# A change to a kernel

A Trainium2 kernel in raw Bass. Each change is traced through the code before it is run; then its result is given, and at the end why.

## The inputs

The reference program's inputs, by name, type and shape:

~~~text
x: float32 [8, 512, 256]
cond_1024: float32 [8, 256]
mask_BxS_bk1: bool [8, 512]
L0_cond_Wq: float32 [256, 256]
L0_cond_bq: float32 [256]
L0_cond_Wk: float32 [256, 256]
L0_cond_bk: float32 [256]
L0_cond_Wv: float32 [256, 256]
L0_cond_bv: float32 [256]
L0_cond_Wo: float32 [256, 256]
L0_cond_bo: float32 [256]
L0_cond_Wln1: float32 [256, 512]
L0_cond_bln1: float32 [512]
L0_cond_Wln2: float32 [256, 512]
L0_cond_bln2: float32 [512]
L0_cond_W1: float32 [256, 1024]
L0_cond_b1: float32 [1024]
L0_cond_W2: float32 [1024, 256]
L0_cond_b2: float32 [256]
L1_cond_W_mod: float32 [256, 1536]
L1_cond_b_mod: float32 [1536]
L1_cond_W_qkv: float32 [256, 3072]
L1_cond_W_out: float32 [1024, 256]
L1_cond_b_out: float32 [256]
L1_cond_W1: float32 [256, 1024]
L1_cond_b1: float32 [1024]
L1_cond_W2: float32 [1024, 256]
L1_cond_b2: float32 [256]
L2_cond_qkv_w: float32 [768, 256]
L2_cond_qkv_b: float32 [768]
L2_cond_proj_w: float32 [256, 256]
L2_cond_proj_b: float32 [256]
L2_cond_fc1_w: float32 [1024, 256]
L2_cond_fc1_b: float32 [1024]
L2_cond_fc2_w: float32 [256, 1024]
L2_cond_fc2_b: float32 [256]
L2_cond_ada_w: float32 [1536, 256]
L2_cond_ada_b: float32 [1536]
L3_cond_norm1_w: float32 [256]
L3_cond_norm1_b: float32 [256]
L3_cond_norm2_w: float32 [256]
L3_cond_norm2_b: float32 [256]
L3_cond_adaln1_W: float32 [256, 768]
L3_cond_adaln1_b: float32 [768]
L3_cond_adaln2_W: float32 [256, 768]
L3_cond_adaln2_b: float32 [768]
L3_cond_in_proj_W: float32 [256, 1024]
L3_cond_conv_w: float32 [512, 1, 4]
L3_cond_conv_b: float32 [512]
L3_cond_x_proj_W: float32 [512, 80]
L3_cond_dt_proj_W: float32 [16, 512]
L3_cond_dt_proj_b: float32 [512]
L3_cond_A_log: float32 [512, 32]
L3_cond_Dp: float32 [512]
L3_cond_out_proj_W: float32 [512, 256]
L3_cond_w1: float32 [256, 384]
L3_cond_w2: float32 [256, 384]
L3_cond_w3: float32 [384, 256]
~~~

## The kernel

This version passes the check below. Parts that the changes do not touch are left out, as marked.

~~~python
import concourse.bass as bass
from concourse import mybir
import math
from contextlib import ExitStack
from dataclasses import dataclass
FP32 = mybir.dt.float32
FP32R = mybir.dt.float32r
BF16 = mybir.dt.bfloat16
U8 = mybir.dt.uint8
ALU = mybir.AluOpType
ACT = mybir.ActivationFunctionType
AX = mybir.AxisListType
P = 128
B, T, D = 8, 512, 256
KEPT = 2
# ... lines 16 to 18 left out
GH = 4
# ... lines 20 to 25 left out
HD = 16
# ... lines 27 to 29 left out
DI = 2 * D
IC = DI // P
NS = 32
DTR = D // 16
NJ = 2
HB = P // NJ
DTL = NS
# ... lines 37 to 41 left out
class Semaphores:
# ... lines 43 to 47 left out
        self.each, self.batch = dict(each), 0
        self.lacking = dict(lacking)
    def __getitem__(self, name):
        return self.of[name]
# ... lines 52 to 58 stand in the diff
        self.region = {name: n for n, (_, _, names) in enumerate(regions) for name in names.split()}
        self.next = [start for start, _, _ in regions]
        self.end = [end for _, end, _ in regions]
    def __call__(self, name, shape, dt):
# ... lines 63 to 66 left out
        assert self.next[n] <= self.end[n], (self.tag, name, self.next[n], self.end[n])
# ... lines 68 to 71 left out
class First:
    S: object
    load: object
# ... lines 75 to 77 left out
    scaled: object
# ... lines 79 to 81 left out
    scale: int
# ... lines 83 to 110 left out
    def modulate(self, nc, act, c, of):
# ... lines 112 to 114 left out
        nc.scalar.activation(self.hT[:, c, :], of, ACT.Identity, bias=self.cur[:, self.shift + c:self.shift + c + 1],
                             scale=self.cur[:, self.scale + c:self.scale + c + 1]).then_inc(self.S["hT"], 1)
# ... lines 117 to 123 left out
class Norm:
    def __init__(self, sb, S, ident, half, eps):
        self.S, self.ident, self.half, self.eps = S, ident, half, eps
# ... lines 127 to 135 left out
        S = self.S
# ... lines 137 to 141 left out
    def scaled(self, nc, dve, x, n):
        S = self.S
        dve.wait_ge(*S.at("rstd", n + 1))
        if n or S.batch:
            dve.wait_ge(*S.at("hT_filled", DC * n))
        for t in range(TT):
            nc.vector.tensor_scalar(self.xn[:, t, :], x[:, t, :], self.mv[:, n, t, 0:1], self.rs[:, n, t:t + 1],
                                    ALU.subtract, ALU.mult).then_inc(S["xn"], 1)
    def gpsimd(self, nc, pool, n):
        S = self.S
# ... lines 152 to 157 left out
        S = self.S
# ... lines 159 to 164 left out
    def scalar(self, nc, act, n, banks, hT, cur, scale, shift):
        S = self.S
        for c in range(DC):
            act.wait_ge(*S.at("hT_filled", DC * n + c + 1))
            nc.scalar.activation(hT[:, c, :], banks[c], ACT.Identity, bias=cur[:, shift + c:shift + c + 1],
                                 scale=cur[:, scale + c:scale + c + 1]).then_inc(S["hT"], 1)
class NormAhead:
    def __init__(self, norm, consts, sb, hT, mod0, n_mod, scale, shift):
        self.norm, self.x, self.mod, self.hT = norm, consts["x"], consts["mod"], hT
        self.mod0, self.n_mod, self.scale, self.shift = mod0, n_mod, scale, shift
# ... lines 175 to 180 left out
    def scaled(self, nc, dve, b, n):
        self.norm.scaled(nc, dve, self.of(b), n)
# ... lines 183 to 191 left out
    def first(self, nc, banks):
# ... lines 193 to 208 left out
        self.S, self.mod, self.columns = S, mod, columns
        self.rows = sb("gate_rows", [P, len(columns), D], FP32)
        self.dram = nc.dram_tensor(f"{tag}_gates_dram", (B, len(columns), D), FP32, kind="Internal").ap()
# ... lines 212 to 223 left out
def residual(nc, dve, S, banks, bias, gate, tmp, x_b, n, filled):
    steps = (bias is not None) + (gate is not None) + 1
# ... lines 226 to 237 left out
    dve.wait_ge(*S.at("res", 2 * steps * (n + 1)))
AHEAD_AT = 5
def mlp_tensor(nc, pe, S, banks, hT, w1, w2, g, norm, ahead=None):
# ... lines 241 to 255 left out
    for t in range(TT):
# ... lines 257 to 259 left out
        if t % 2:
            last.then_inc(S["down_filled"], 1)
# ... lines 262 to 267 left out
class Modulation:
    FIRST, REST = range(0, MOD1), range(MOD1, MODS)
    def __init__(self, nc, consts, io, sb, banks):
# ... lines 271 to 280 left out
        sem = nc.alloc_semaphore
# ... lines 282 to 372 left out
def narrow_attention_layer(nc, consts, io, tag, mod0, eps, masked, spill, pool_of, regions):
# ... lines 374 to 398 left out
    if True:
        sb = Arena(nc, tag, regions)
# ... lines 401 to 424 left out
        scratch = nc.dram_tensor(f"{tag}_parts_dram", (DC, 2, P, SPLIT, T), BF16, kind="Internal").ap()
# ... lines 426 to 431 left out
        S = Semaphores(pool_of, LN_SEMS + [
            "load", "ones", "ones_in", "late", "cur", "gate_out", "gate_rows", "qk_filled", "v_filled", "qk", "part1", "rest", "part2",
            "part3", "v", "parts_out0", "parts_out1", "parts_out2", "parts_out3", "stacks0", "stacks1", "valid_in",
            "mask_in", "max_filled", "max_taken", "max_high", "max_low", "max_turned", "max_rows", "st_filled",
            "exp", "av", "oT", "turned", "rec", "normed", "oT_norm", "y_filled", "res", "up_filled", "gelu",
            "down_filled", "mlp_out", "mlp_res"], {
# ... lines 438 to 451 left out
        LOADS, LATE = 6, 5 + 2 * GH
        def load(sp):
            for to, of in ((wq, "wq"), (wk, "wk"), (wv, "wv")):
                sp.dma_start(to[:, :, :], io[tag + of].rearrange("(c p) n -> p c n", p=P)).then_inc(S["load"], 16)
            sp.dma_start(bqk[:, 0:DC], io[tag + "bq"]).then_inc(S["load"], 16)
            sp.dma_start(bqk[:, DC:2 * DC], io[tag + "bk"]).then_inc(S["load"], 16)
            sp.dma_start(bv[:, :], io[tag + "bv"].unsqueeze(0).broadcast_to([P, D])).then_inc(S["load"], 16)
        def late_sync(sp):
            for to, of in ((w1, "w1"), (w2, "w2")):
                sp.dma_start(to[:, :, :], io[tag + of].rearrange("(c p) n -> p c n", p=P)).then_inc(S["late"], 16)
            for to, of in ((bo, "bo"), (b2, "b2")):
                sp.dma_start(to[:, :], io[tag + of].unsqueeze(0).broadcast_to([P, D])).then_inc(S["late"], 16)
            sp.dma_start(b1[:, :], io[tag + "b1"]).then_inc(S["late"], 16)
# ... lines 465 to 467 left out
            for j in range(GH):
                for k in range(2):
                    row = (2 * j + k) * HD
                    sp.dma_start(wo[row:row + HD, :, :], wo_v[j, k]).then_inc(S["late"], 16)
        def valid_sync(sp, b):
            if masked:
                sp.dma_start(pm[:, :], io["valid"][bass.ds(b, 1), :].broadcast_to([P, T])).then_inc(S["valid_in"], 16)
# ... lines 475 to 602 left out
        def first_tensor_project(pe):
            pe.wait_ge(*S.at("load", 16 * LOADS))
# ... lines 605 to 621 left out
        def first_vector_stats(dve):
            dve.wait_ge(*S.at("load", 16 * LOADS))
# ... lines 624 to 658 left out
        first = First(
# ... lines 660 to 861 left out
        def scalar_batch(act, b, F):
# ... lines 863 to 866 left out
            for n in range(0, TILES, 2):
# ... lines 868 to 870 left out
                nc.scalar.activation(probs[:, n % SLOTS:n % SLOTS + 2, :], pair(n), ACT.Exp,
                                     scale=float(HD) ** -0.5).then_inc(S["exp"], 1)
# ... lines 873 to 905 left out
            if more:
                for k in range(2):
                    act.wait_ge(*S.at("down_filled", k + 1))
# ... lines 909 to 912 left out
        def tensor_batch(pe, b, F):
# ... lines 914 to 959 left out
            if b == 0:
                pe.wait_ge(*S.at("late", 16 * LATE))
# ... lines 962 to 1008 left out
            for t in range(TT):
                for j in range(MC):
# ... lines 1011 to 1013 left out
                    if t % 2 and j == MC - 1:
                        last.then_inc(S["down_filled"], 1)
# ... lines 1016 to 1056 left out
def wide_attention_layer(nc, consts, io, tag, mod0, eps, pool_of, regions):
# ... lines 1058 to 1060 left out
    PAIRS = H // 2
    UNITS = PAIRS * TT
# ... lines 1063 to 1066 left out
    LEAD_PAIRS = 2
# ... lines 1068 to 1073 left out
    if True:
        sb = Arena(nc, tag, regions)
# ... lines 1076 to 1092 left out
        S = Semaphores(pool_of, LN_SEMS + [
            "load", "late", "cur", "gate_out", "gate_rows", "proj_filled", "proj", "st_filled", "neg_max", "exp", "rec",
            "normed", "tr_filled0", "tr_filled1", "probs_T0", "probs_T1", "av", "oT", "y_filled", "res", "up_filled",
            "gelu", "down_filled"], {
            "cur_ahead": 1, "stats": 2 * TT, "aggr": 2 * TT, "var_eps": 2, "rstd": 2, "xn": 2 * TT, "hT_filled": 2 * DC,
            "hT": 2 * DC, "cur": 1, "gate_rows": 16, "proj_filled": PROJ, "proj": PROJ,
# ... lines 1099 to 1106 left out
        QK, TR, PV, PROJ_BANK = 0, 4, 6, 7
        UP_BANKS = (2, 3, 4, 5)
        def load(sp):
            for to, of in ((wq, "wq"), (wk, "wk"), (wv, "wv")):
                sp.dma_start(to[:, :, :], io[tag + of].rearrange("(c p) n -> p c n", p=P)).then_inc(S["load"], 16)
        def late_sync(sp):
            for to, of in ((wo, "wo"), (w1, "w1"), (w2, "w2")):
                sp.dma_start(to[:, :, :], io[tag + of].rearrange("(c p) n -> p c n", p=P)).then_inc(S["late"], 16)
            for to, of in ((bo, "bo"), (b2, "b2")):
                sp.dma_start(to[:, :], io[tag + of].unsqueeze(0).broadcast_to([P, D])).then_inc(S["late"], 16)
            sp.dma_start(b1[:, :], io[tag + "b1"]).then_inc(S["late"], 16)
        def project(pair, which, to):
# ... lines 1119 to 1123 left out
            else:
                both = slice(pair // 2 * 2 * P, (pair // 2 + 1) * 2 * P)
# ... lines 1126 to 1147 left out
        def take_max(u):
            both = psum[:, QK + 2 * (u % 2):QK + 2 * (u % 2) + 2, :]
# ... lines 1150 to 1163 left out
        def first_tensor_project(pe):
            pe.wait_ge(*S.at("load", 16 * 3))
# ... lines 1166 to 1193 left out
        first = First(
# ... lines 1195 to 1199 left out
        pair_of = lambda m: (m // 3 + LEAD_PAIRS) % PAIRS
# ... lines 1201 to 1284 left out
        def scalar_batch(act, b, F):
# ... lines 1286 to 1295 left out
            for u in range(UNITS):
# ... lines 1297 to 1309 left out
                if u in AHEAD_AT_UNIT and more:
# ... lines 1311 to 1313 left out
                    nc.scalar.activation(hT[:, c, :], bank[PROJ_BANK], ACT.Identity,
                                         bias=ahead.cur[:, shift1 + c:shift1 + c + 1],
                                         scale=ahead.cur[:, scale1 + c:scale1 + c + 1]).then_inc(S["hT"], 1)
# ... lines 1317 to 1342 left out
        def tensor_batch(pe, b, F):
# ... lines 1344 to 1405 left out
            for u in range(0, UNITS, 2):
                both = (u, u + 1)
# ... lines 1408 to 1424 left out
            if b == 0:
                pe.wait_ge(*S.at("late", 16 * 6))
# ... lines 1427 to 1476 left out
            for t in range(TT):
                for j in range(MC):
# ... lines 1479 to 1481 left out
                    if t % 2 and j == MC - 1:
                        last.then_inc(S["down_filled"], 1)
# ... lines 1484 to 1518 left out
        return first, body
def mamba_layer(nc, consts, io, tag, mod0, eps, spilled, store, store_half, pool_of, regions):
    ident, ones, mod, x = consts["ident"], consts["ones"], consts["mod"], consts["x"]
    shift1, scale1, gate1, shift2, scale2, gate2 = (k * DC for k in range(6))
    n_mod = 6 * DC
    PAD = TAPS - 1
# ... lines 1525 to 1535 stand in the diff
    pool_scaled = lambda groups: sum(pool_ops(k) for k in range(2, min(groups + 1, 2 * GROUPS))) \
        + (pool_ops(0) + pool_ops(1) if groups == UNITS // IC else 0)
# ... lines 1538 to 1544 stand in the diff
    ROWS = DTL + 2 * NS
    dt_rows = (slice(0, DTL), slice(2 * NS, 2 * NS + DTL))
    c_rows = (slice(DTL, DTL + NS), slice(0, NS))
    b_rows = (slice(DTL + NS, DTL + 2 * NS), slice(NS, 2 * NS))
# ... lines 1549 to 1556 stand in the diff
        xpw = sb("xproj", [P, IC, DTL + ROWS], FP32)
        dtw = sb("dtw", [ROWS, DI], FP32)
        wout = sb("wout", [P, IC, D], FP32)
        w1, w2 = sb("w1", [P, DC, HID], FP32), sb("w2", [P, DC, HID], FP32)
# ... lines 1561 to 1563 left out
        a_neg = sb("a_neg", [P, GROUPS, IC, 2], FP32)
# ... lines 1565 to 1568 left out
        dtx_T = sb("dtx_T", [P, 2, TT, DI], FP32)
        b_T = sb("b_T", [P, 2, TT, NS], FP32)
        dt_rep = sb("dt_rep", [P, 2, IC, 2, T], FP32)
        mid_st, mid_mv = sb("mid_stats", [P, TT, 6], FP32), sb("mid_mean_var", [P, TT, 2], FP32)
        mid_ve, mid_rs, mid_bias = (sb(n, [P, TT], FP32) for n in ("mid_var_eps", "mid_rstd", "mid_bias"))
        S = Semaphores(pool_of, LN_SEMS + [
            "zeroed", "load", "load_a", "a_neg", "gather", "late", "cur", "gate_out", "gate_rows", "pads", "in_filled", "in_taken", "tap0", "taps", "xs",
            "dc_filled", "dc", "bT_filled", "bT", "c_out", "dt_filled", "dt", "y_first", "y_init", "dtx",
            "dtxT_filled", "dtxT_fwd", "dtxT_back", "zero", "c_rep", "dtxB", "dtxB_pool", "dtxB_vec", "decay", "bx_filled", "scan",
            "hc", "hc_last", "norm_bias", "mlp_add", "y_sum", "y_added", "gated", "y_filled", "res", "up_filled", "tanh", "silu", "prod",
            "down_filled"], {
            "cur_ahead": 1, "stats": 2 * TT, "aggr": 2 * TT, "var_eps": 2, "rstd": 2, "xn": 2 * TT, "hT_filled": 2 * DC,
# ... lines 1581 to 1588 stand in the diff
        s_spill, s_out, x_dram = spilled
        s_dt_rep = [nc.alloc_semaphore(f"{tag}_dt_rep{c}") for c in range(IC)]
        PER_CHUNK = 16 * 2 * NJ
        dt_rep_of = lambda b: PER_CHUNK * (b + 1)
        s_dt_back = nc.alloc_semaphore(f"{tag}_dt_back")
# ... lines 1594 to 1604 left out
        c_dram = nc.dram_tensor(f"{tag}_c_dram", (2, NS, T), FP32, kind="Internal").ap()
# ... lines 1606 to 1608 left out
        dc = sb("dt_and_c", [ROWS, 2, T], FP32)
        gates = Gates(nc, tag, sb, S, mod, [mod0 + gate1, mod0 + gate2])
        tmp = sb("res_tmp", [P, 2, 2, D], FP32)
        x_slot = lambda b: x[:, b % KEPT, :, :]
        hT_mlp = x[:, KEPT + 3, :, :].rearrange("p (c u) d -> p c (u d)", c=DC)
        mlp_tmp = x[:, KEPT + 3, :, :].rearrange("p (k u) d -> p k u d", k=2)
        hid = x[:, KEPT + 4:KEPT + 6, :, :].rearrange("p b t d -> p (b t d)")[:, 0:HC * T].rearrange("p (j t) -> p j t", t=T)
        xp = sb("x_padded", [P, IC, T + 2 * PAD], FP32)
# ... lines 1617 to 1623 stand in the diff
        hc_rest = sb("hc", [P, HCS - 3, 2, T], FP32)
        def hc_of(i):
            n = i % HCS
            if n >= 3:
                return hc_rest[:, n - 3, :, :]
            return x[:, KEPT + n, :, :].rearrange("p (s u) d -> p s (u d)", s=2)
        def zero_gpsimd(pool):
            nc.gpsimd.memset(xpw[:, :, :], 0.0).then_inc(S["zeroed"], 1)
            nc.gpsimd.memset(dtw[:, :], 0.0).then_inc(S["zeroed"], 1)
        def load(sp):
            sp.dma_start(win[:, :, :], io[tag + "win"].rearrange("(c p) n -> p c n", p=P)).then_inc(S["load"], 16)
            sp.dma_start(cw[:, :, :], io[tag + "conv_w"].rearrange("(c p) k -> p c k", p=P)).then_inc(S["load"], 16)
            sp.dma_start(cb[:, :], io[tag + "conv_b"]).then_inc(S["load"], 16)
            xpv = io[tag + "xp"].rearrange("(c p) n -> p c n", p=P)
            sp.wait_ge(*S.at("zeroed", 2))
            sp.dma_start(xpw[:, :, c_rows[0]], xpv[:, :, DTR + NS:DTR + 2 * NS]).then_inc(S["load"], 16)
            sp.dma_start(xpw[:, :, b_rows[0]], xpv[:, :, DTR:DTR + NS]).then_inc(S["load"], 16)
            for w, col in ((0, 0), (1, ROWS)):
                sp.dma_start(xpw[:, :, col:col + DTR], xpv[:, :, 0:DTR]).then_inc(S["load"], 16)
                sp.dma_start(dtw[dt_rows[w].start:dt_rows[w].start + DTR, :], io[tag + "dtw"]).then_inc(S["load"], 16)
        LOADS = 9
        def late_sync(sp):
            for to, of in ((wout, "wout"), (w1, "w1"), (w2, "w2"), (w3, "w3")):
                sp.dma_start(to[:, :, :], io[tag + of].rearrange("(c p) n -> p c n", p=P)).then_inc(S["late"], 16)
# ... lines 1648 to 1650 left out
        def negative_a(act):
            act.wait_ge(*S.at("load_a", 48))
            nc.scalar.activation(a_neg[:, :, :, :], a_neg[:, :, :, :], ACT.Exp).then_inc(S["a_neg"], 1)
            act.wait_ge(*S.at("a_neg", 1))
            nc.scalar.activation(a_neg[:, :, :, :], a_neg[:, :, :, :], ACT.Copy, scale=-1.0).then_inc(S["a_neg"], 1)
# ... lines 1656 to 1663 stand in the diff
                nc.scalar.activation(dtx_B[:, (k + 1) % 2, t, :, j, :],
                                     dtx_T[:, w, t, :].rearrange("p (b d) -> p b d", d=HB), ACT.Copy,
                                     scale=b_T[:, w, t, NJ * g + j:NJ * g + j + 1]).then_inc(S["dtxB"], 1)
        def scale_last(k, ops):
            w, g, _ = split(k * IC)
            for op in ops:
                t, j = op // NJ, op % NJ
                nc.gpsimd.tensor_scalar(dtx_B[:, (k + 1) % 2, t, :, j, :],
                                        dtx_T[:, w, t, :].rearrange("p (b d) -> p b d", d=HB),
                                        b_T[:, w, t, NJ * g + j:NJ * g + j + 1], 1.0,
                                        ALU.mult, ALU.mult).then_inc(S["dtxB_pool"], 1)
        def scale_first(dve):
            w, g, _ = split(0)
            for op in range(VEC_OPS):
                t, j = op // NJ, op % NJ
                nc.vector.tensor_scalar(dtx_B[:, 1, t, :, j, :], dtx_T[:, w, t, :].rearrange("p (b d) -> p b d", d=HB),
                                        b_T[:, w, t, NJ * g + j:NJ * g + j + 1], None,
                                        ALU.mult).then_inc(S["dtxB_vec"], 1)
# ... lines 1682 to 1689 stand in the diff
            k, c = i // IC, i % IC
            for s in range(2):
                for t in range(TT):
# ... lines 1693 to 1695 left out
            last.then_inc(S["bx_filled"], 1)
        def between_sync(sp):
# ... lines 1698 to 1700 left out
            for c in range(IC):
                sp.wait_ge(*S.at("dt", c + 1))
                for s in range(2):
                    for j in range(NJ):
                        sp.dma_start(dt_rep[half(j), 0, c, s, :], dt_all[half(s), c, 0, :]).then_inc(s_dt_rep[c], 16)
            sp.wait_ge(*S.at("c_out", 32))
        def back_sync(sp):
            for c in range(IC):
                for s in range(2):
                    for j in range(NJ):
                        sp.dma_start(dt_rep[half(j), 1, c, s, :], dt_all[half(s), c, 1, :]).then_inc(s_dt_back, 16)
# ... lines 1712 to 1753 left out
        def tail_scalar(act):
# ... lines 1755 to 1757 left out
            def take_rows(k):
                for c in range(DC):
                    act.wait_ge(*S.at("hT_filled", DC * k + c + 1))
                    nc.scalar.activation(hT_mlp[:, c, cols(k)], bank[c][:, cols(k)], ACT.Identity,
                                         bias=cur[:, shift2 + c:shift2 + c + 1],
                                         scale=cur[:, scale2 + c:scale2 + c + 1]).then_inc(S["hT"], 1)
# ... lines 1764 to 1774 left out
        def tail_tensor(pe):
# ... lines 1776 to 1801 left out
            for k in range(2):
# ... lines 1803 to 1808 left out
                last.then_inc(S["down_filled"], 1)
        def between_gpsimd(pool, end, begin):
# ... lines 1811 to 1813 left out
            if begin and end:
                pool.wait_ge(*S.at("scan", UNITS))
                pads(pool)
            if end:
                norm.gpsimd(nc, pool, 1 if begin else 0)
            if begin:
                pool.wait_ge(*S.at("taps", 2 * (TAPS - 1) * IC))
# ... lines 1821 to 1828 stand in the diff
            dve.wait_ge(*S.at("pads", 2))
            for c in chunks:
                for j in range(1, TAPS):
# ... lines 1832 to 1839 left out
        def between_vector(dve, x_end, nxt, gate):
            end, begin = x_end is not None, nxt < B
            if begin and end:
# ... lines 1843 to 1848 left out
            elif end:
# ... lines 1850 to 1858 left out
            def take_back(c):
                dve.wait_ge(*S.at("dtxT_filled", 2 * c + 2))
                nc.vector.tensor_copy(dtx_T[:, 1, :, c * P:(c + 1) * P],
                                      dtxT_bank(c, 1).rearrange("p (t d) -> p t d", t=TT)).then_inc(S["dtxT_back"], 1)
# ... lines 1863 to 1867 left out
            if end:
# ... lines 1869 to 1874 left out
            if end:
                norm.scaled(nc, dve, x_end, 1)
            y_init(2)
            y_init(3)
            if end:
# ... lines 1880 to 1895 left out
            dve.wait_ge(*S.at("dtxT_fwd", IC))
# ... lines 1897 to 1904 left out
        def take_x(act, banks, scanned=False):
            act.wait_ge(*S.at("pads", 2))
            for c in range(IC):
# ... lines 1908 to 1913 left out
                for w in range(2):
                    src = xp[:, c, 0:T] if w == 0 else xp[:, c, T + 2 * PAD - 1:2 * PAD - 1:-1]
                    nc.scalar.activation(xs[:, c, w, :], src, ACT.Identity, bias=cb[:, c:c + 1],
                                         scale=cw[:, c, 0:1]).then_inc(S["tap0"], 1)
        def between_scalar(act, end, begin, nxt):
# ... lines 1919 to 1922 left out
            elif end:
# ... lines 1924 to 1928 left out
            def y_first(c):
                act.wait_ge(*S.at("xs", 2 * (c + 1)))
                if end:
                    act.wait_ge(*S.at("gated", c + 1))
                nc.scalar.activation(y[:, c, :], xs[:, c, 0, :], ACT.Copy,
                                     scale=dp[:, c:c + 1]).then_inc(S["y_first"], 1)
# ... lines 1935 to 1942 left out
            def take_forward(c):
                act.wait_ge(*S.at("dtxT_filled", 2 * c + 1))
                nc.scalar.activation(dtx_T[:, 0, :, c * P:(c + 1) * P],
                                     dtxT_bank(c, 0).rearrange("p (t d) -> p t d", t=TT),
                                     ACT.Copy).then_inc(S["dtxT_fwd"], 1)
# ... lines 1948 to 1959 left out
            for w in range(2):
                act.wait_ge(*S.at("dc_filled", w + 1))
                nc.scalar.activation(dc[:, w, :], bank[DC_BANKS[w]][0:ROWS, :], ACT.Copy).then_inc(S["dc"], 1)
# ... lines 1963 to 1966 left out
            if not end:
                negative_a(act)
            first_decay(act, 0, nxt)
            take_forward(2)
            take_forward(3)
# ... lines 1972 to 1977 stand in the diff
                first_decay(act, i, nxt)
            if end:
                tanh_up(act, 0, 0)
        def tanh_up(act, j, behind):
            act.wait_ge(*S.at("up_filled", j + 1 - behind))
            nc.scalar.activation(hid[:, j, :], bank[UP_BANKS[j][0]], ACT.Tanh, scale=0.5).then_inc(S["tanh"], 1)
        def first_decay(act, i, b):
            act.wait_ge(s_dt_rep[split(i)[2]], dt_rep_of(b))
# ... lines 1986 to 1993 left out
        def between_tensor(pe, end, begin):
            if end:
# ... lines 1996 to 2002 left out
                        last.then_inc(S["y_filled"], 1)
            if not begin:
                tail_tensor(pe)
                return
            def project_x(c):
                pe.wait_ge(*S.at("xs", 2 * (c + 1)))
                for w in range(2):
                    last = nc.tensor.matmul(bank[DC_BANKS[w]][0:ROWS, :], xpw[:, c, x_cols[w]], xs[:, c, w, :],
                                            start=(c == 0), stop=(c == IC - 1))
                    if c == IC - 1:
                        last.then_inc(S["dc_filled"], 1)
            def project_dt(c):
# ... lines 2015 to 2017 left out
                if c == 2 and end:
# ... lines 2019 to 2021 left out
                for w in range(2):
                    last = nc.tensor.matmul(dt_banks(c)[:, w, :], dtw[dt_rows[w], c * P:(c + 1) * P],
                                            dc[dt_rows[w], w, :], start=True, stop=True)
                last.then_inc(S["dt_filled"], 1)
            def fill_dtx_T(c):
# ... lines 2027 to 2029 left out
                else:
                    pe.wait_ge(*S.at("dtxT_fwd", c - 1))
                    pe.wait_ge(*S.at("dtxT_back", c - 1))
                for w in range(2):
# ... lines 2034 to 2036 left out
                    last.then_inc(S["dtxT_filled"], 1)
            def first_fill(i):
                pe.wait_ge(*S.at("dtxB", scaled(UNITS // IC) if end else OPS - pool_ops(0) - VEC_OPS))
                pe.wait_ge(*S.at("dtxB_pool", pool_scaled(UNITS // IC) - pool_ops(1) if end else pool_ops(0)))
                pe.wait_ge(*S.at("dtxB_vec", VEC_OPS))
# ... lines 2042 to 2047 left out
            if end:
# ... lines 2049 to 2061 left out
            if end:
# ... lines 2063 to 2065 left out
            if end:
                up_half(pe, 0, 1).then_inc(S["up_filled"], 1)
            fill_dtx_T(3)
            if end:
                pe.wait_ge(*S.at("dtxT_fwd", IC))
                pe.wait_ge(*S.at("dtxT_back", IC))
                up_half(pe, 1, 0)
            first_fill(0)
            pe.wait_ge(*S.at("dtxT_fwd", IC))
            pe.wait_ge(*S.at("dtxT_back", IC))
            first_fill(1)
            if end:
# ... lines 2078 to 2086 left out
        def mlp_step(pe, i):
# ... lines 2088 to 2097 left out
            if i == 5:
# ... lines 2099 to 2102 left out
                last.then_inc(S["down_filled"], 1)
                down(pe, 2, 2)
            if i == 6:
                for j in range(HC):
                    last = down(pe, 3, j)
                last.then_inc(S["down_filled"], 1)
        FIRST_BANKS = (7, 6, 0, 1)
        def first_sync(sp):
            sp.dma_start(dtb[:, :], io[tag + "dtb"]).then_inc(S["load_a"], 16)
            sp.dma_start(dp[:, :], io[tag + "dp"]).then_inc(S["load_a"], 16)
            sp.dma_start(a_neg[:, :, :, :].rearrange("p g c s -> p (g c s)"), io[tag + "alog"]).then_inc(S["load_a"], 16)
            between_sync(sp)
        def first_tensor_project(pe):
            pe.wait_ge(*S.at("load", 16 * LOADS))
            pe.wait_ge(*S.at("hT", DC))
            for m in range(IC):
                project_in(pe, m, FIRST_BANKS)
# ... lines 2120 to 2125 left out
        first = First(
            S=S, load=load, sync=first_sync, rstd=lambda pool: norm.gpsimd(nc, pool, 0),
            stats=lambda dve: ahead.stats(nc, dve, 0, 0), scaled=lambda dve: ahead.scaled(nc, dve, 0, 0),
            xn=norm.xn, hT=hT, cur=ahead.cur, scale=scale1, shift=shift1,
# ... lines 2130 to 2135 left out
        def sync_batch(sp, b):
            begin, x_of_b = about(b)
            if S.batch:
                sp.wait_ge(*S.at("dtxT_filled", 0))
            for k in range(UNITS // IC):
# ... lines 2141 to 2148 left out
                w, g, _ = split(k * IC)
                if k >= CS:
                    sp.wait_ge(*S.at("hc", IC * (k - CS + 1)))
                for j in range(NJ):
                    sp.dma_start(c_rep[half(j), k % CS, :],
                                 c_dram[w, NJ * g + j, :].unsqueeze(0).broadcast_to([HB, T]))\
                        .then_inc(S["c_rep"], 16)
                if k == 0:
                    back_sync(sp)
                if k == CS - 1 and b == 0:
                    late_sync(sp)
                    gates.columns_out(sp)
                sp.wait_ge(*S.at("c_rep", 16 * NJ * (k + 1)))
            if begin:
                between_sync(sp)
            else:
                for k in range(2):
                    sp.wait_ge(*S.at("res", 2 * RES_STEPS + RES_STEPS * (k + 1)))
                    store_half(sp, b, k)
        def gpsimd_batch(pool, b):
            begin, x_of_b = about(b)
            for i in range(UNITS - 1):
                k = i // IC + 1
                if i % IC == 0 and 2 <= k < UNITS // IC:
                    pool.wait_ge(*S.at("bx_filled", IC * (k - 1) - FILLED))
                    scale_last(k, (OPS - pool_ops(k),))
                if i % IC == 1 and 2 <= k < UNITS // IC and pool_ops(k) == 2:
                    scale_last(k, (OPS - 1,))
                if i % IC == 0:
                    pool.wait_ge(*S.at("c_rep", 16 * NJ * (i // IC + 1)))
# ... lines 2179 to 2182 left out
                if i in ADD_AT and S.batch:
                    k = ADD_AT.index(i)
                    x_half = x_slot(b - 1)[:, 2 * k:2 * k + 2, :]
# ... lines 2186 to 2191 stand in the diff
                    pool.wait_ge(*S.at("y_sum", i - HCS + 1))
                pool.wait_ge(*S.at("scan", i + 1))
                nc.gpsimd.tensor_tensor(hc_of(i), h[:, i % HS, :, :], c_of(i),
# ... lines 2195 to 2213 left out
            between_gpsimd(pool, True, begin)
        def vector_batch(dve, b):
            begin, x_of_b = about(b)
# ... lines 2217 to 2230 stand in the diff
                nc.vector.tensor_tensor(sz[:, c, :], y_psum[:, c, :], sz[:, c, :], ALU.mult).then_inc(S["gated"], 1)
            for i in range(UNITS):
                scan_unit(i)
                w, g, c = split(i)
                if i in PRODUCTS_AFTER and S.batch:
                    mlp_products(dve, PRODUCTS_AFTER.index(i), HC)
                if i in RESIDUAL_AFTER and S.batch:
                    k = RESIDUAL_AFTER.index(i)
                    dve.wait_ge(*S.at("down_filled", k - 1))
# ... lines 2240 to 2242 left out
                if i == STATS_AFTER and begin:
                    if b + 1 >= KEPT:
                        dve.wait_ge(s_x_in, 16 * (b + 2 - KEPT))
# ... lines 2246 to 2250 left out
                if i == UNITS - 1:
                    dve.wait_ge(*S.at("scan", UNITS))
                    dve.wait_ge(*S.at("c_rep", 16 * NJ * (UNITS // IC)))
                    dve.wait_ge(*S.at("y_sum", UNITS - HCS))
                    nc.vector.tensor_tensor(hc_of(i), h[:, i % HS, :, :], c_of(i),
                                            ALU.mult).then_inc(S["hc_last"], 1)
            between_vector(dve, x_of_b, b + 1, gate)
        def scalar_batch(act, b):
            begin, x_of_b = about(b)
            def scales(q):
                k, c = q // IC, q % IC
                if c == 0 and k >= 2:
# ... lines 2263 to 2287 stand in the diff
            between_scalar(act, True, begin, b + 1)
        def tensor_batch(pe, b):
            begin, x_of_b = about(b)
            def fill(i):
                k, c = i // IC, i % IC
                if c == 0 and k:
                    pe.wait_ge(*S.at("dtxB", scaled(k)))
                    pe.wait_ge(*S.at("dtxB_pool", pool_scaled(k)))
                if i >= 2:
                    pe.wait_ge(*S.at("scan", i - 1))
                fill_bx(i)
            def y_sum(i):
                w, g, c = split(i)
# ... lines 2301 to 2306 left out
                for s in range(2):
                    row = hc_of(i)[:, s, :] if w == 0 else hc_of(i)[:, s, ::-1]
                    last = nc.tensor.matmul(y_psum[half(s), c, :], gather[:, :], row,
                                            start=(w == 0 and g == 0), stop=(w == 1 and g == GROUPS - 1))
# ... lines 2311 to 2316 left out
            for i in range(UNITS):
                if FILLED <= i + 1 < UNITS:
# ... lines 2319 to 2323 left out
                if i == UNITS - 1 and begin:
                    pe.wait_ge(*S.at("scan", UNITS - 1))
# ... lines 2326 to 2337 left out
            if begin:
                pe.wait_ge(*S.at("scan", UNITS))
                project_in(pe, 2)
                project_in(pe, 3)
            if b == 0:
                pe.wait_ge(*S.at("late", 16 * 4))
# ... lines 2344 to 2374 left out
_INPUTS = {
# ... lines 2376 to 2398 left out
    "l3_win": lambda a: a["L3_cond_in_proj_W"], "l3_conv_w": lambda a: a["L3_cond_conv_w"].reshape(DI, TAPS),
# ... lines 2400 to 2407 left out
def _by_group(a_log):
    a = a_log.reshape(IC, 2, HB, NS // NJ, NJ)
    return a.transpose(4, 2, 3, 0, 1).reshape(P, NS // NJ * IC * 2)
# ... lines 2411 to 2415 left out
REGIONS0 = [(BASE, 186528, "wq wk wv wo w1 w2 bqk bv bo b2 b1 cur qk parts q_stack k_stack v_and_ones row_max max_rows probs oT "
                        "max_cols rec o_by_query o_normed"),
            (186528, END, "g res_tmp ln_stats ln_mean_var ln_var_eps ln_rstd ln_xn hT hT_mlp cur_ahead")]
# ... lines 2419 to 2442 left out
REGIONS3 = [
    (51744, 81440, "silu_z y w1 w2 w3 wout"),
    (81440, 81536, "conv_w conv_b"),
    (81536, 93824, "win xproj dtw"),
    (93824, 126592, "dt_rep"),
# ... lines 2448 to 2453 stand in the diff
    (180128, 196512, "dt"),
    (196544, 229312, "dtx_B"),
    (196544, 212928, "res_tmp"),
# ... lines 2457 to 2460 left out
def program(nc, io, out):
    for name, dt, rows in (("valid", FP32, B), ("valid16", BF16, B), ("bar16", BF16, B), ("ones16", BF16, 1)):
        io[name] = nc.dram_tensor(f"{name}_dram", (rows, T), dt, kind="Internal").ap()
    with ExitStack() as ctx:
        sb = lambda n, s, d: ctx.enter_context(nc.sbuf_tensor(n, s, d))
# ... lines 2466 to 2470 left out
        consts["psum"] = ctx.enter_context(nc.psum_tensor("psum", [P, 8, T], FP32))
        s_spill, s_out = nc.alloc_semaphore("spill"), nc.alloc_semaphore("out")
        x_dram = nc.dram_tensor("x_dram", (B, P, TT, D), FP32, kind="Internal").ap()
# ... lines 2474 to 2478 left out
        def store(sp, b):
            sp.dma_start(out[b].rearrange("(t p) d -> p t d", p=P), consts["x"][:, b % KEPT, :, :]).then_inc(s_out, 16)
        def store_half(sp, b, k):
            sp.dma_start(out[b].rearrange("(t p) d -> p t d", p=P)[:, 2 * k:2 * k + 2, :],
                         consts["x"][:, b % KEPT, 2 * k:2 * k + 2, :]).then_inc(s_out, 16)
# ... lines 2484 to 2494 left out
def kernel(**inputs):
# ... lines 2496 to 2501 left out
    for name, lay in _INPUTS.items():
        a = np.ascontiguousarray(lay(given))
        arrays[f"in_{name}"] = a
        io[name] = nc.dram_tensor(f"in_{name}", a.shape, mybir.dt.from_np(a.dtype), kind="ExternalInput").ap()
# ... lines 2506 to 2509 left out
~~~

## The check

Each version is built for the chip and then run in the instruction-level simulator with its race detector on. The run must end, and the outputs must be finite and agree with the reference within bounds. A version can fail by a data race, a semaphore race, a deadlock, NaN or inf, wrong values, a read of memory that it has not written, or a refusal by the build. The simulator fills memory that was never written with NaN and refuses most reads of bytes that still belong to an earlier tile. The race detector takes semaphore waits and drains, with what follows from them, as order. Queue order serves between TensorE's matmuls and transposes, except in the row-tile case below; on another engine it does not order a compute instruction's write after an earlier compute instruction's read, whatever the distance. It also counts as data races, when nothing orders them, two engines on one PSUM bank and 32-partition quadrant, reads included; two matmuls from different row tiles of one tiling mode into one bank and quadrant; and two Pool instructions in which different Q7 cores both read or both write the same 16 partitions, the cores being counted from each operand's start partition. A wait on an engine's compute instruction covers its earlier compute instructions. Most reads of SBUF or PSUM bytes last written under another tensor's name are refused, padding included.

## Change 1, to the kernel above

~~~diff
--- before.py
+++ after.py
@@ -52,7 +52,7 @@
     def at(self, name, n):
         lacking = self.lacking.get(name, 0) if self.batch == B - 1 else 0
         return self.of[name], self.batch * self.each.get(name, 0) - lacking + n
-BASE, END = 51744, 229344
+X_BASE, BASE, END = 16512, 51744, 229344
 class Arena:
     def __init__(self, nc, tag, regions):
         self.nc, self.tag = nc, tag
@@ -1525,11 +1525,16 @@
     GROUPS = NS // NJ
     UNITS = 2 * GROUPS * IC
     OPS = TT * NJ
-    DECAYS, HS, HCS, CS = 3, 3, 7, 4
+    HS, HCS, CS = 3, 7, 4
     PAIRS_AHEAD = 6
+    CYCLE = 2 * IC
+    PAIRED = 2
+    SINGLE = PAIRED * CYCLE
+    DECAYS_AT = {-3: ((0, 0), (0, 1)), -2: ((1, 0),), -1: ((1, 1), (2, 0)), 0: ((2, 1),), 1: ((3, 0),), 2: ((3, 1),)}
+    SCALES_AT = {0: (0, 1), 1: (2, 3), 2: (4, 5, 6), 3: (0, 1, 2), 4: (3, 4, 5, 6)}
     RES_STEPS = 2
     ADDED_AT = tuple(range(4 * IC, 8 * IC, IC))
-    pool_ops = lambda k: {0: 2, 1: 4}.get(k, 1 + k % 2)
+    pool_ops = lambda k: {0: 2, 1: 4}.get(k, 1)
     VEC_OPS = 3
     scaled = lambda groups: sum(OPS - pool_ops(k % (2 * GROUPS)) for k in range(1, groups + 1)) \
         - (VEC_OPS if groups == UNITS // IC else 0)
@@ -1538,7 +1543,9 @@
     PRODUCTS_AFTER, RESIDUAL_AFTER, ADD_AT, STORE_AT, ROWS_FIRST_AT = (0, 1, 4), (6, 7), (8, 9), 3, 10
     BEHIND, CATCH_UP = 7, 80
     FILLED = 2
-    DECAYED = DECAYS - 1
+    DECAYED = 2
+    decayed = lambda i: 2 * (i + 1) if i < SINGLE else 2 * SINGLE + 2 * IC * (i // CYCLE - PAIRED) + 2 * (i % IC + 1)
+    ZEROED, ZEROED_LATE = 4, 1
     STATS_AFTER, BIAS_AFTER, COLUMNS_AFTER, SCALED_AFTER = UNITS // 2, UNITS // 2 + 4, UNITS - 4, UNITS - 4
     CUR_AFTER = UNITS // 4
     SKEW = 2
@@ -1549,8 +1556,7 @@
     x_cols = (slice(0, ROWS), slice(DTL, DTL + ROWS))
     half = lambda k: slice(HB * k, HB * (k + 1))
     def split(i):
-        w, g, c = i // (GROUPS * IC), i // IC % GROUPS, i % IC
-        return w, g, c
+        return i // IC % 2, i // (2 * IC), i % IC
     if True:
         sb = Arena(nc, tag, regions)
         win = sb("win", [P, DC, 2 * DI], FP32)
@@ -1581,8 +1587,8 @@
             "hT": 2 * DC, "cur": 1, "gate_rows": 16, "pads": 2, "in_filled": 2 * IC,
             "in_taken": 2 * IC, "tap0": 2 * IC, "taps": 2 * (TAPS - 1) * IC, "xs": 2 * IC, "dc_filled": 2, "dc": 2,
             "bT_filled": 1, "bT": 1, "c_out": 32, "dt_filled": IC, "dt": IC, "y_first": IC, "y_init": IC, "dtx": IC,
-            "dtxT_filled": 2 * IC, "dtxT_fwd": IC, "dtxT_back": IC, "dtxB_vec": VEC_OPS, "zero": 1, "c_rep": 16 * NJ * UNITS // IC,
-            "dtxB": scaled(UNITS // IC), "dtxB_pool": pool_scaled(UNITS // IC), "decay": 2 * UNITS, "bx_filled": UNITS,
+            "dtxT_filled": 2 * IC, "dtxT_fwd": IC, "dtxT_back": IC, "dtxB_vec": VEC_OPS, "zero": ZEROED + ZEROED_LATE, "c_rep": 16 * NJ * UNITS // IC,
+            "dtxB": scaled(UNITS // IC), "dtxB_pool": pool_scaled(UNITS // IC), "decay": decayed(UNITS - 1), "bx_filled": UNITS,
             "scan": UNITS, "hc": UNITS - 1, "hc_last": 1, "norm_bias": 2, "y_sum": UNITS, "y_added": IC, "gated": IC, "y_filled": 2,
             "res": 2 * RES_STEPS + 2, "mlp_add": 2, "up_filled": HC, "tanh": HC, "silu": HC, "prod": HC, "down_filled": 2})
         s_x_in = nc.alloc_semaphore(f"{tag}_x_in")
@@ -1617,7 +1623,21 @@
         xs = sb("xs", [P, IC, 2, T], FP32)
         dt_all = sb("dt", [P, IC, 2, T], FP32)
         dtx_B = sb("dtx_B", [P, 2, TT, IC * 2, NJ, HB], FP32)
-        decay = sb("decay", [P, DECAYS, 2, T], FP32)
+        decay = sb("decay", [P, IC - 1, 2, T], FP32)
+        room = sb("room", [P, (END - X_BASE) // 4], FP32)
+        X_AT, XN_AT, HT_AT, DECAY_AT, DC_AT = ((at - X_BASE) // 4 for at in (X_BASE, 219648, 223744, 147136, 212928))
+        SLOT = 2 * T
+        fwd_slots = (XN_AT, HT_AT, X_AT + (KEPT + 4) * SLOT, X_AT + (KEPT + 5) * SLOT)
+        back_slots = (DC_AT, DECAY_AT, DECAY_AT + SLOT, DECAY_AT + 2 * SLOT)
+        def slot_of(i):
+            w, g, c = split(i)
+            return back_slots[c] if w or i < SINGLE and c >= 2 else fwd_slots[c]
+        def decay_of(i):
+            return room[:, slot_of(i):slot_of(i) + SLOT]
+        def pair_of(c, s):
+            low, high = sorted((fwd_slots[c], back_slots[c]))
+            both = bass.AP(room[:, :].tensor, low + s * T + 1, [[(END - X_BASE) // 4, P], [high - low, 2], [1, T - 1]])
+            return both, low == fwd_slots[c]
         c_rep = sb("c_rep", [P, CS, T], FP32)
         h_buf = sb("h", [P, HS * 2 * T + SKEW], FP32)
         h = h_buf[:, SKEW:].rearrange("p (r s t) -> p r s t", r=HS, s=2)
@@ -1656,8 +1676,10 @@
             act.wait_ge(*S.at("a_neg", 2))
         def scale_pair(q):
             k, c = q // IC, q % IC
+            scale_ops(k, (2 * c, 2 * c + 1))
+        def scale_ops(k, ops):
             w, g, _ = split(k * IC)
-            for op in (2 * c, 2 * c + 1):
+            for op in ops:
                 if op >= OPS - pool_ops(k) or k == 0 and op < VEC_OPS:
                     continue
                 t, j = op // NJ, op % NJ
@@ -1682,8 +1704,12 @@
         def decay_unit(i):
             w, g, c = split(i)
             for s in range(2):
-                nc.scalar.activation(decay[:, i % DECAYS, s, 1:T], dt_rep[:, w, c, s, 1:T], ACT.Exp,
+                nc.scalar.activation(decay_of(i)[:, s * T + 1:(s + 1) * T], dt_rep[:, w, c, s, 1:T], ACT.Exp,
                                      scale=a_neg[:, g, c, s:s + 1]).then_inc(S["decay"], 1)
+        def decay_pair(g, c, s):
+            both, forward_first = pair_of(c, s)
+            steps = dt_rep[:, :, c, s, 1:T] if forward_first else dt_rep[:, ::-1, c, s, 1:T]
+            nc.scalar.activation(both, steps, ACT.Exp, scale=a_neg[:, g, c, s:s + 1]).then_inc(S["decay"], 1)
         def c_of(i):
             return c_rep[:, i // IC % CS, :].unsqueeze(1).broadcast_to([P, 2, T])
         def fill_bx(i):
@@ -1821,8 +1847,12 @@
                 nc.gpsimd.memset(decay[:, :, :, 0:1], 0.0).then_inc(S["zero"], 1)
                 pool.wait_ge(*S.at("bT", 1))
                 pool.wait_ge(*S.at("dtxT_fwd", IC))
+                pool.wait_ge(*S.at("dtxT_back", IC))
                 pool.wait_ge(*S.at("hT", (2 if end else 1) * DC))
                 pool.wait_ge(*S.at("c_out", 32))
+                for at in (XN_AT, HT_AT, DC_AT):
+                    nc.gpsimd.memset(room[:, at:at + SLOT].rearrange("p (s t) -> p s t", s=2)[:, :, 0:1], 0.0)\
+                        .then_inc(S["zero"], 1)
                 scale_last(0, range(OPS - pool_ops(0), OPS))
                 scale_last(1, range(OPS - pool_ops(1), OPS))
         def convolve(dve, chunks=range(IC)):
@@ -1972,6 +2002,7 @@
             act.wait_ge(*S.at("c_out", 32))
             act.wait_ge(*S.at("bT", 1))
             act.wait_ge(*S.at("dtxT_fwd", IC))
+            act.wait_ge(*S.at("dtxT_back", IC))
             for q in range(IC):
                 scale_pair(q)
             for i in range(1, DECAYED):
@@ -2186,6 +2217,11 @@
                     pool.wait_ge(*S.at("res", k - 1))
                     nc.gpsimd.tensor_tensor(x_half, x_half, mlp_tmp[:, k, :, :], ALU.add).then_inc(S["mlp_add"], 1)
                     pool.wait_ge(*S.at("mlp_add", k - 1))
+                if i == ADD_AT[-1] + 1:
+                    if S.batch:
+                        pool.wait_ge(*S.at("down_filled", 0))
+                    nc.gpsimd.memset(x[:, KEPT + 4:KEPT + 6, :, :].rearrange("p b (s u) d -> p b s (u d)", s=2)[:, :, :, 0:1],
+                                     0.0).then_inc(S["zero"], 1)
                 if i == 0 and b == 0:
                     pool.wait_ge(s_spill, 16 * (B - KEPT))
                 if i >= HCS:
@@ -2217,14 +2253,16 @@
             def scan_unit(i):
                 if i == 0 and S.batch:
                     dve.wait_ge(*S.at("zero", 0))
+                if i == SINGLE:
+                    dve.wait_ge(*S.at("zero", ZEROED_LATE))
                 if i >= FILLED or S.batch:
                     dve.wait_ge(*S.at("bx_filled", i + 1 - FILLED))
                 if i >= DECAYED or S.batch:
-                    dve.wait_ge(*S.at("decay", 2 * (i + 1 - DECAYED)))
+                    dve.wait_ge(*S.at("decay", decayed(i) - 2 * DECAYED))
                 if i >= HS:
                     dve.wait_ge(*S.at("hc", i - HS + 1))
                 both = lambda part: part.rearrange("p s t -> p (s t)")
-                nc.vector.tensor_tensor_scan(both(h[:, i % HS, :, :]), both(decay[:, i % DECAYS, :, :]),
+                nc.vector.tensor_tensor_scan(both(h[:, i % HS, :, :]), decay_of(i),
                                              both(bx_psum(i)), 0.0, ALU.mult, ALU.add).then_inc(S["scan"], 1)
             def gate(c):
                 dve.wait_ge(*S.at("y_sum", UNITS - IC + c + 1))
@@ -2263,25 +2301,42 @@
                     act.wait_ge(*S.at("bx_filled", IC * (k - 1) - FILLED))
                 scale_pair(q)
             def decays(i):
-                if i >= DECAYS:
-                    act.wait_ge(*S.at("scan", i - DECAYS + 1))
+                if i >= IC:
+                    act.wait_ge(*S.at("scan", i - IC + 1))
                 if i < IC:
                     act.wait_ge(s_dt_rep[i], dt_rep_of(b))
-                if i == UNITS // 2:
+                if i == IC:
                     act.wait_ge(s_dt_back, dt_back_of(b))
                 decay_unit(i)
+            def pairs(g, r):
+                for c, s in DECAYS_AT.get(r, ()):
+                    if g == PAIRED and c == 2:
+                        act.wait_ge(*S.at("zero", ZEROED_LATE))
+                    act.wait_ge(*S.at("scan", CYCLE * g + c - IC + 1))
+                    decay_pair(g, c, s)
+            def scales_by_cycle(g, r):
+                k = 2 * g + 1 if r < 3 else 2 * g + 2
+                if r in SCALES_AT and 2 * PAIRED <= k < UNITS // IC:
+                    if SCALES_AT[r][0] == 0:
+                        act.wait_ge(*S.at("bx_filled", IC * (k - 1) - FILLED))
+                    scale_ops(k, SCALES_AT[r])
             for q in range(IC, PAIRS_AHEAD):
                 scales(q)
             for i in range(UNITS):
                 if i in PRODUCTS_AFTER[1:] and S.batch:
                     tanh_up(act, PRODUCTS_AFTER.index(i), HC)
-                if i + DECAYED < UNITS:
+                if i + DECAYED < SINGLE:
                     decays(i + DECAYED)
-                if i + PAIRS_AHEAD < UNITS:
+                if i + PAIRS_AHEAD < SINGLE:
                     scales(i + PAIRS_AHEAD)
+                g, r = (i + 3) // CYCLE, (i + 3) % CYCLE - 3
+                if PAIRED <= g < GROUPS:
+                    pairs(g, r)
+                scales_by_cycle(g, r)
                 if i == SCALED_AFTER and begin:
                     act.wait_ge(*S.at("norm_bias", 2))
                     act.wait_ge(*S.at("bx_filled", UNITS - IC - FILLED))
+                    act.wait_ge(*S.at("scan", UNITS - CYCLE + 1))
                     for t in range(TT):
                         nc.scalar.activation(norm.xn[:, t, :], x_slot(b + 1)[:, t, :], ACT.Identity,
                                              bias=mid_bias[:, t:t + 1], scale=mid_rs[:, t:t + 1]).then_inc(S["xn"], 1)
@@ -2448,6 +2503,7 @@
     (126592, 147104, "c_rep h"),
     (126592, 142976, "xs"),
     (147136, 159424, "decay"),
+    (X_BASE, END, "room"),
     (147136, 159424, "x_padded"),
     (159424, 180128, "dtx_T b_T gate_rows a_neg gather dtb dp cur mid_stats mid_mean_var mid_var_eps mid_rstd mid_bias"),
     (180128, 196512, "hc"),
~~~

### Trace

1. Hunks in the diff's order.
 - `X_BASE` = 16512 is added beside `BASE` and `END`.
 - Constants: `DECAYS` goes, `CYCLE` = 8, `SINGLE` = 16, `DECAYS_AT`, `SCALES_AT`, `pool_ops` 1 for k >= 2, `decayed`, `ZEROED` = 4, `ZEROED_LATE` = 1.
 - `split` now alternates direction per group of four units.
 - Semaphore totals of "zero" and "decay".
 - `decay` gets IC - 1 slots. `room` [P, 53208] FP32 is new, with `slot_of`, `decay_of`, `pair_of`.
 - `scale_ops` is split from `scale_pair`. `decay_unit` writes through `room`; `decay_pair` is new.
 - Pool between batches: a wait on dtxT_back and three memsets in `room`. ScalarE gets the same wait.
 - Pool in the batch: a memset of column 0 in x slots 6 and 7.
 - VectorE: a wait on "zero" at unit 16, a new "decay" count, scan input `decay_of(i)`.
 - ScalarE: `pairs`, `scales_by_cycle`, and a wait on scan before xn.
 - `REGIONS3`: `room` over X_BASE to END.

2. Does `room` fit its region? END - X_BASE = 229344 - 16512 = 212832 bytes, and 53208 * 4 = 212832, a multiple of 32. The three decay slots take 3 * 1024 * 4 = 12288 bytes, exactly 147136 to 159424. Both fit to the byte.

3. Is the paired output a legal operand? Dim 0 steps one row, 53208. The middle step is high - low. XN_AT = 50784, HT_AT = 51808, DC_AT = 49104, DECAY_AT = 32656. With X_AT = 0 the last two forward slots are 6144 and 7168. The differences are 1680, 19152, 27536 and 27536. The Trainium skill's SBUF page says a step of 32768 fails the 16-bit field; all four are below that, and each pattern stays in the row. For c = 0 the low slot is the backward one and `dt_rep[:, ::-1, ...]` reverses to match. Legal.

4. Do the decay counts agree? UNITS = 128. `decayed(15)` = 32; `decayed(16)` = 32 + 0 + 2 = 34, which the two activations of c = 0 supply. `decayed(20)` is 34 too, the pair having filled both directions. `decayed(127)` = 32 + 8 * 13 + 8 = 144. Issued: 16 * 2 + 14 groups * 8 = 144. The body's waits leave out the four increments made before it, as the old `2 * (i + 1 - DECAYED)` did. No mismatch.

5. Do the "zero" counts agree? In the body the late memset gives 1, then the next between phase gives 1 + 3 = 4, total 5. Batch 1, unit 0 waits for 1 * 5 + 0 = 5, which is 1 late plus 4 between. Unit 16 of batch 0 waits for 1. Consistent.

6. Can a decay write overtake a scan still reading the slot? `decays(i)` waits scan i - 3, so unit i - 4 is done. Slots c = 2, 3 repeat every four units before unit 16, so that is enough; c = 0, 1 alternate over eight. For g = 2, c = 0, issued at i = 13, the wait is scan 16 + 0 - 3 = 13, so units 0 to 12 are done; XN was last read by unit 8 and DC by unit 12. For g = 15, c = 3 the wait is scan 120, so unit 119 is done. The xn write at the end waits scan 121, which covers unit 120, the last reader of XN. These reuses are closed.

7. Can the pairs deadlock with the scan? Unit 16 needs the pair that waits scan 13, and unit 19 needs the pair that waits scan 16. Every wait points to a smaller unit. The late memset at Pool i = 10 waits only for the earlier MLP's down_filled, and unit 16 comes after. No cycle in the printed lines. The slots at x 6 and 7 hold `hid`, whose last matmul that wait covers.

8. Who writes the bytes of each scan's decay input, and under which name? The scan of unit 0 reads `decay_of(0)`, all 1024 elements at XN_AT. Elements 1..511 and 513..1023 come from `decay_unit` through `room`. Elements 0 and 512 come from `nc.gpsimd.memset(room[:, at:at + SLOT]...)` for XN_AT, HT_AT and DC_AT. Unit 0 is clean, and so is unit 1 at HT_AT.

9. The same question for unit 2. `split(2)` = (0, 0, 2); with i < SINGLE and c >= 2 `slot_of` gives back_slots[2] = DECAY_AT + 1024 = 33680. `decay_unit` writes `[s * T + 1:(s + 1) * T]`, so elements 0 and 512 are never written through `room` here. Their last writer is `nc.gpsimd.memset(decay[:, :, :, 0:1], 0.0)`, under the name `decay`. Region "decay" and region "room" are separate names in `REGIONS3`. The scan reads the whole slot as `room`, so it reads two columns per partition last written under another tensor's name. Does a later line rewrite them through `room`? The added loop names only XN_AT, HT_AT, DC_AT, so the DECAY_AT slots are left out. The check refuses such a read. Numerically those bytes are 0.0, but the rule is on the name.

10. The late slots repeat it. `memset(x[:, KEPT + 4:KEPT + 6, ...][:, :, :, 0:1])` writes under `x`, and unit 18 (forward, c = 2) reads at 6144 through `room`. This is also refused, but later than unit 2.

11. Do other moved orders hold? `scales_by_cycle` covers ops 0..6 of groups k >= 4 in the body, seven per group, and Pool does one, total 8 = OPS. k = 4 is due at g = 1, r = 3 (i = 11), ops 0 to 2, then ops 3 to 6 at r = 4. Group 5 follows from r = 0 of g = 2. The body of `Arena.__call__` is partly left out, so how it names tensors is not printed; the `name` argument suggests one tensor per name.

12. Weighing: counts, slot reuse and operand forms close. The fault met first is the scan of unit 2 in batch 0, whose column-0 bytes were written as `decay` and are read as `room`. It does not depend on the schedule. The forecast is a refused read of bytes that belong to another tensor.

Verdict before the run: it reads memory that it has not written, or goes out of bounds (chance of passing: 14 in 100).

### Result

The version failed with a data race.

~~~text
RaceCondition: Single-core race (core 0)
WRITE(l3__room_190) without proper synchronization with prior op WRITE(l3__dtx_B_188) which is DVE instruction #3511, but this WRITE is only synchronized with DVE instructions through #3508.
Prior Instruction I-21955 : DVE TensorScalarPtr out=[dt.float32@l3__dtx_B_188_set+5120:[[8192, 128], [128, 8], [1, 64]]] in=[dt.float32@l3__dtx_T_167_set+512:[[4096, 128], [1, 512]], dt.float32@l3__b_T_168_set+32:[[256, 128], [1, 1]]] op0=AluOpType.mult reverse0=False op1=AluOpType.bypass reverse1=False apply_transpose=False is_tensor_scalar_addr=False is_scalar_tensor_tensor=False is_tensor_tensor_scan=False negate_second_output=False  update:S[body1_40]++1
Current Instruction I-19727 :  PL Memset wait:S[body1_27]>=32 out=[dt.float32@l3__room_190_set+50784:[[53208, 128], [512, 2]]] mode=Const constant=0  update:S[body1_36]++1
~~~

## Trying a fix

The prior DVE write is op 2 of `scale_first`: dtx_B starts at byte 196544, so element 5120 is byte 217024, and its eight runs of 256 bytes lie 512 apart. The Pool memset at room element 50784 is byte 219648, inside the sixth run. The added line naming XN_AT, HT_AT and DC_AT set this off: all three slots lie in dtx_B's second half, which holds group 0 and every even group during the scans. A wait would only let decays overwrite live operands. A repair must supply slots outside dtx_B. Three decay slots and x slots 5, 6 and 7 suffice if forward chunks share two, with later scan waits; units below 16 use the three-slot ring. Column 0 must also be written through `room`, which steps 9 and 10 rightly asked.

~~~diff
--- before.py
+++ after.py
@@ -1531,5 +1531,6 @@
     PAIRED = 2
     SINGLE = PAIRED * CYCLE
-    DECAYS_AT = {-3: ((0, 0), (0, 1)), -2: ((1, 0),), -1: ((1, 1), (2, 0)), 0: ((2, 1),), 1: ((3, 0),), 2: ((3, 1),)}
+    RING = 3
+    DECAYS_AT = {-3: ((0, 0), (0, 1)), -2: ((1, 0),), -1: ((1, 1),), 1: ((2, 0), (2, 1)), 2: ((3, 0), (3, 1))}
     SCALES_AT = {0: (0, 1), 1: (2, 3), 2: (4, 5, 6), 3: (0, 1, 2), 4: (3, 4, 5, 6)}
     RES_STEPS = 2
@@ -1546,5 +1547,5 @@
     DECAYED = 2
     decayed = lambda i: 2 * (i + 1) if i < SINGLE else 2 * SINGLE + 2 * IC * (i // CYCLE - PAIRED) + 2 * (i % IC + 1)
-    ZEROED, ZEROED_LATE = 4, 1
+    ZEROED, ZEROED_LATE = 1, 1
     STATS_AFTER, BIAS_AFTER, COLUMNS_AFTER, SCALED_AFTER = UNITS // 2, UNITS // 2 + 4, UNITS - 4, UNITS - 4
     CUR_AFTER = UNITS // 4
@@ -1626,11 +1627,13 @@
         decay = sb("decay", [P, IC - 1, 2, T], FP32)
         room = sb("room", [P, (END - X_BASE) // 4], FP32)
-        X_AT, XN_AT, HT_AT, DECAY_AT, DC_AT = ((at - X_BASE) // 4 for at in (X_BASE, 219648, 223744, 147136, 212928))
+        X_AT, DECAY_AT = ((at - X_BASE) // 4 for at in (X_BASE, 147136))
         SLOT = 2 * T
-        fwd_slots = (XN_AT, HT_AT, X_AT + (KEPT + 4) * SLOT, X_AT + (KEPT + 5) * SLOT)
-        back_slots = (DC_AT, DECAY_AT, DECAY_AT + SLOT, DECAY_AT + 2 * SLOT)
+        fwd_slots = (X_AT + (KEPT + 3) * SLOT, X_AT + (KEPT + 4) * SLOT) * 2
+        back_slots = (X_AT + (KEPT + 5) * SLOT, DECAY_AT + SLOT, DECAY_AT + 2 * SLOT, DECAY_AT)
         def slot_of(i):
             w, g, c = split(i)
-            return back_slots[c] if w or i < SINGLE and c >= 2 else fwd_slots[c]
+            if i < SINGLE:
+                return DECAY_AT + i % RING * SLOT
+            return back_slots[c] if w else fwd_slots[c]
         def decay_of(i):
             return room[:, slot_of(i):slot_of(i) + SLOT]
@@ -1845,5 +1848,6 @@
             if begin:
                 pool.wait_ge(*S.at("taps", 2 * (TAPS - 1) * IC))
-                nc.gpsimd.memset(decay[:, :, :, 0:1], 0.0).then_inc(S["zero"], 1)
+                nc.gpsimd.memset(room[:, DECAY_AT:DECAY_AT + RING * SLOT].rearrange("p (s t) -> p s t", t=T)[:, :, 0:1],
+                                 0.0).then_inc(S["zero"], 1)
                 pool.wait_ge(*S.at("bT", 1))
                 pool.wait_ge(*S.at("dtxT_fwd", IC))
@@ -1851,7 +1855,4 @@
                 pool.wait_ge(*S.at("hT", (2 if end else 1) * DC))
                 pool.wait_ge(*S.at("c_out", 32))
-                for at in (XN_AT, HT_AT, DC_AT):
-                    nc.gpsimd.memset(room[:, at:at + SLOT].rearrange("p (s t) -> p s t", s=2)[:, :, 0:1], 0.0)\
-                        .then_inc(S["zero"], 1)
                 scale_last(0, range(OPS - pool_ops(0), OPS))
                 scale_last(1, range(OPS - pool_ops(1), OPS))
@@ -2221,5 +2222,6 @@
                     if S.batch:
                         pool.wait_ge(*S.at("down_filled", 0))
-                    nc.gpsimd.memset(x[:, KEPT + 4:KEPT + 6, :, :].rearrange("p b (s u) d -> p b s (u d)", s=2)[:, :, :, 0:1],
+                    late_slots = room[:, X_AT + (KEPT + 3) * SLOT:X_AT + (KEPT + 6) * SLOT]
+                    nc.gpsimd.memset(late_slots.rearrange("p (s t) -> p s t", t=T)[:, :, 0:1],
                                      0.0).then_inc(S["zero"], 1)
                 if i == 0 and b == 0:
@@ -2302,6 +2304,6 @@
                 scale_pair(q)
             def decays(i):
-                if i >= IC:
-                    act.wait_ge(*S.at("scan", i - IC + 1))
+                if i >= RING:
+                    act.wait_ge(*S.at("scan", i - RING + 1))
                 if i < IC:
                     act.wait_ge(s_dt_rep[i], dt_rep_of(b))
@@ -2311,7 +2313,7 @@
             def pairs(g, r):
                 for c, s in DECAYS_AT.get(r, ()):
-                    if g == PAIRED and c == 2:
+                    if g == PAIRED and c == 0:
                         act.wait_ge(*S.at("zero", ZEROED_LATE))
-                    act.wait_ge(*S.at("scan", CYCLE * g + c - IC + 1))
+                    act.wait_ge(*S.at("scan", CYCLE * g + c - (IC - 1 if c < 2 else 1)))
                     decay_pair(g, c, s)
             def scales_by_cycle(g, r):
~~~

No decay slot overlaps dtx_B now. Pair steps are 2048, 27536, 29584 and 26512. Chunks 2 and 3 wait until their shared forward slot has been scanned, and chunk 1 of the first pair waits for unit 13, its slot's last ring user. The "zero" total becomes 2, while "decay" stays 144. The risks are an unprinted use of x slot 5, the unprinted base address of x, and an ordering fault in the new unit order that this race hid. Chance of passing: 66 in 100.

The patched version passed the check.

The run confirms that the patched version passes the whole check; it was not run on a chip. The patch cures the fault by moving the slots off `dtx_B`. It keeps the paired exponentials but gives up some run-ahead: chunk 2 shares a forward slot with chunk 0 and chunk 3 with chunk 1, so chunks 2 and 3 wait for later scans, and units below 16 go back to three slots. `act.wait_ge(*S.at("scan", UNITS - CYCLE + 1))` before xn now guards no slot and could go. The renamed column-0 memsets were not tested alone.

## Why change 1 failed

The rule is the check's: two engines' writes to the same bytes need a wait between them, and bytes whose contents are still to be read must not be overwritten until those reads are done. The Trainium skill's overview calls unsynchronised concurrent access to the same memory a real hazard, so the kernel would be unsafe on a chip too. Before the change, `decay` lay at bytes 147136 to 159424, apart from `dtx_B`.

The trace in hindsight. Step 8 went wrong: "Unit 0 is clean, and so is unit 1 at HT_AT." It asked only under which name the bytes were written. Step 6 closed slot reuse against earlier scans alone, and step 12 relied on it and put the first fault at the scan of unit 2. Step 3 computed 50784, 51808 and 49104 correctly, but no step turned them back into byte addresses to compare with the printed `(196544, 229312, "dtx_B")`.

Steps 9 and 10 named a different fault, column 0 written as `decay` or `x` and read as `room`. By the check's rule on names it is likely real, but the run stopped earlier. The patched version writes those columns through `room`, so no run shows whether the old form would be refused.

To carry over. When a change reaches existing memory through a new overlay tensor at fixed offsets, convert each offset to a byte range and compare it with every region live at that time, in addition to checking reuse among the overlay's own slots.
